# A change to a kernel

A Trainium2 kernel in raw Bass. Each change is traced through the code before it is run; then its result is given, and at the end why.

## The inputs

From the reference program:

~~~python
kernel_name = 'mk_recurrent_d2_jaxref_r8_1ae5a8'
~~~

The reference program's inputs, by name, type and shape:

~~~text
L0_attn_x: float32 [4, 1024, 256]
L0_attn_wq: float32 [256, 256]
L0_attn_wk: float32 [256, 256]
L0_attn_wv: float32 [256, 256]
L0_attn_wo: float32 [256, 256]
L0_ffn_w1: float32 [704, 256]
L0_ffn_w2: float32 [704, 256]
L0_ffn_w3: float32 [256, 704]
L1_attn_W_attn: float32 [256, 768]
L1_attn_b_attn: float32 [768]
L1_attn_W_proj: float32 [256, 256]
L1_attn_b_proj: float32 [256]
L1_ffn_w_gate: float32 [256, 1024]
L1_ffn_w_up: float32 [256, 1024]
L1_ffn_w_down: float32 [1024, 256]
~~~

## The kernel

This version passes the check below. Parts that the changes do not touch are left out, as marked.

~~~python
from contextlib import ExitStack
import concourse.bass as bass
from concourse import mybir
F32 = mybir.dt.float32
F32R = mybir.dt.float32r
BF16 = mybir.dt.bfloat16
ALU = mybir.AluOpType
ACT = mybir.ActivationFunctionType
AX = mybir.AxisListType
P = 128
BANK = 512
B, T, D = 4, 1024, 256
HEADS, DH = 16, 16
KI = D // P
TILES = T // P
HG = 4
GROUPS = HEADS // HG
HC = P // DH
VW = 32
HID = (704, 1024)
EPS_LN = 1e-5
NEG = -1e30
LOWEST = -3e38
SPLITS = 96
# ... lines 25 to 32 stand in the diff
def semaphore(nc, known, name):
    if name not in known:
        known[name] = nc.alloc_semaphore(name)
    return known[name]
def split_weights(nc, name, raw_dram, width, high, low):
    with ExitStack() as ctx:
        raw = ctx.enter_context(nc.sbuf_tensor(f"{name}_raw", [P, width], F32))
        loaded = nc.alloc_semaphore(f"{name}_loaded")
        high_done = nc.alloc_semaphore(f"{name}_high_done")
        low_done = nc.alloc_semaphore(f"{name}_low_done")
        block = ctx.enter_context(nc.Block())
        @block.sync
        def _(sp):
            sp.dma_start(raw[:], raw_dram).then_inc(loaded, 16)
        @block.scalar
        def _(act):
            act.wait_ge(loaded, 16)
            nc.scalar.activation(high, raw[:], ACT.Copy).then_inc(high_done, 1)
        @block.vector
        def _(dve):
            dve.wait_ge(high_done, 1)
            nc.vector.tensor_tensor(low, raw[:], high.bitcast(F32), ALU.subtract).then_inc(low_done, 1)
            dve.wait_ge(low_done, 1)
def ternary_weights(nc, name, raw_dram, width, out, pieces, floor, eps, count, gammas):
    with ExitStack() as ctx:
# ... lines 58 to 68 left out
        half = ctx.enter_context(nc.sbuf_tensor(f"{name}_half", [P, 2, n], F32))
# ... lines 70 to 72 left out
        def _(sp):
            sp.dma_start(raw[:], raw_dram).then_inc(loaded, 16)
        @block.scalar
        def _(act):
# ... lines 77 to 81 left out
        def _(pe):
# ... lines 83 to 85 left out
        def _(dve):
# ... lines 87 to 106 left out
def layer_norm_dve(nc, dve, k, sems, bufs):
    x_loaded, bn_done, stats_done, rstd_done, xn_done, stood_alone, xn_free = sems
# ... lines 109 to 122 left out
        ins = nc.vector.tensor_scalar(xn[:, i], x_in[:, i], mv[:, i, 0:1], rstd[:, i:i + 1],
                                      ALU.subtract, ALU.mult)
    ins.then_inc(xn_done, 1)
def ffn_pass(nc, known, layer, x_dram, g_dram, w_up_parts, w_down_parts, gammas, consts):
    sparse = layer == 1
    NCH = 4 if sparse else 3
# ... lines 129 to 133 left out
    with ExitStack() as ctx:
        def sb(nm, shape, dt):
            return ctx.enter_context(nc.sbuf_tensor(f"f{layer}_{nm}", shape, dt))
        counts = []
        def sem(nm):
            counts.append(semaphore(nc, known, f"ffn_{nm}"))
            return counts[-1]
# ... lines 141 to 159 left out
        ps_xT = ctx.enter_context(nc.psum_tensor(f"f{layer}_ps_xT", [P, KI, BANK], F32))
        ps_down = ctx.enter_context(nc.psum_tensor(f"f{layer}_ps_down", [P, 2, BANK], F32))
        x_loaded, bn_done, stats_done, rstd_done, xn_done = (
            sem("x_loaded"), sem("bn_done"), sem("stats_done"), sem("rstd_done"), sem("xn_done"))
        half_set, stood_alone = sem("half_set"), sem("stood_alone")
        turned, xT_high, xT_ready = sem("turned"), sem("xT_high"), sem("xT_ready")
        gate_full, up_full, gate_taken, hid_done = sem("gate_full"), sem("up_full"), sem("gate_taken"), sem("hid_done")
        mag_done, beats_done, votes_done, kept = sem("mag_done"), sem("beats_done"), sem("votes_done"), sem("kept")
        high_done, low_done = sem("high_done"), sem("low_done")
# ... lines 169 to 175 left out
        def rows(v, k):
            return v[bass.ds(k, 1)].rearrange("o p i d -> p (o i) d")
# ... lines 178 to 199 left out
            def inverse_deviation(k):
                pool.wait_ge(stats_done, BASE + k * 5 + 5)
                nc.gpsimd.tensor_tensor(rstd[:], var_eps[:], minus_half[:], ALU.pow).then_inc(rstd_done, 1)
# ... lines 203 to 352 left out
        def _(pe):
            def turn(k):
                for ki in range(KI):
# ... lines 356 to 358 left out
                    for i in range(BT):
                        ins = nc.tensor.transpose(ps_xT[:, ki, i * P:(i + 1) * P], xn[:, i, ki * P:(ki + 1) * P], ident)
                    ins.then_inc(turned, 1)
            def up(k, half):
                for m in range(NCH):
# ... lines 364 to 367 left out
                    for which, taken, full in ((0, gate_taken, gate_full), (1, hid_done, up_full)):
                        pe.wait_ge(taken, BASE + n - 1)
                        out = ps_up[0:w, 2 * n_par(half, m) + which]
                        for ki in range(KI):
                            for c, (wp, xp) in enumerate(passes):
                                ins = nc.tensor.matmul(out, w_up_parts[wp][:, which, ki, half * NCH + m, 0:w],
                                                       xT[xp][:, ki], start=(ki == 0 and c == 0),
                                                       stop=(ki == KI - 1 and c == len(passes) - 1))
                        ins.then_inc(full, 1)
            def down(k, half):
                q = k * 2 + half
                pe.wait_ge(low_done, BASE + (q + 1) * NCH)
                if half == 0:
                    pe.wait_ge(g_done, BASE + k * 2)
                for i in range(BT):
                    for m in range(NCH):
                        w = MEMB[half * NCH + m]
                        for c, (wp, hp) in enumerate(passes):
                            ins = nc.tensor.matmul(
# ... lines 387 to 391 left out
                ins.then_inc(down_done, 1)
# ... lines 393 to 400 left out
                up(k, 1)
            down(BLOCKS - 1, 0)
            down(BLOCKS - 1, 1)
SLOTS = 48
# ... lines 405 to 417 stand in the diff
        if g < GROUPS - 1 or not last:
            at[g][40] = ("m", (g + 1) % GROUPS)
    for n, item in enumerate(PROJECT[1]):
        at[0][1 + 3 * n] = item
    at[GROUPS - 1].update({36: ("o", 0), 45: ("o", 1)})
    if not last:
        for n, item in enumerate(NORM):
            at[1][(8, 11, 30, 34)[n]] = item
        for n, item in enumerate(PROJECT[0]):
            at[2][(1, 4, 9, 11, 14, 17)[n]] = item
    return at
def is_ahead(item):
    return item[0] == "x" or (item[0] in "qkv" and item[1] == 0) or item == ("m", 0)
def order_of(last):
    at = small_work(last)
    seq = [at[g][n] for g in range(GROUPS) for n in sorted(at[g])]
    return seq + OUTS
FIRST = NORM + PROJECT[0] + [("m", 0)]
PER = len(order_of(False))
def attention_pass(nc, known, layer, x_dram, g_dram, out_dram, stack_dram, w_parts, w_out_parts, gammas, consts, small, s_qscale):
# ... lines 438 to 446 stand in the diff
        def ps(nm, n):
            return ctx.enter_context(nc.psum_tensor(f"a{layer}_{nm}", [P, n, BANK], F32))
        counts = []
        def sem(nm):
            counts.append(semaphore(nc, known, f"att_{nm}"))
            return counts[-1]
# ... lines 453 to 459 left out
        qk = sb("qk", [P, 2, BANK], F32)
        rest = sb("rest", [P, 2, BANK], F32)
        parts = sb("parts", [P, 2, 3, T], BF16)
        q_stack = sb("q_stack", [P, HEADS, T], BF16)
        k_stack = sb("k_stack", [P, HEADS, T], BF16)
        v = sb("v", [P, TILES, HEADS, VW], F32)
        max_in = sb("max_in", [P, 2, 2, HG, TILES], F32)
        max_tmp = sb("max_tmp", [P, 2, HG, TILES], F32)
        max_parts = sb("max_parts", [P, TILES, HG, MAXROWS], BF16)
# ... lines 469 to 475 stand in the diff
        inverse = sb("inverse", [P, BLKS], F32)
# ... lines 477 to 489 stand in the diff
        small_full = sem("small_full")
        xT_high, xT_ready = sem("xT_high"), sem("xT_ready")
        qk_ready, high_done, rest_done, mid_done, low_done = (
            sem("qk_ready"), sem("high_done"), sem("rest_done"), sem("mid_done"), sem("low_done"))
        parts_stored, stack_loaded, v_ready = sem("parts_stored"), sem("stack_loaded"), sem("v_ready")
# ... lines 495 to 513 stand in the diff
        body_at = {key: n for n, key in enumerate(order_of(False))}
        last_at = {key: n for n, key in enumerate(order_of(True))}
        def small_count(section, it, key):
            if section == "first":
                return first_at[key] + 1
            return len(FIRST) + it * PER + (last_at if section == "last" else body_at)[key] + 1
        def group_no(b, g):
            return b * GROUPS + g
        def step_no(b, g, s):
            return group_no(b, g) * len(STEPS) + s
# ... lines 524 to 530 left out
        def _(sp):
            for s in counts:
                sp.sem_inc(s, BASE)
            def load_x(b, u):
                sp.wait_ge(xT_ready, BASE + (b * 2 + u) * KI)
                sp.dma_start(x_in[:], rows(x_half, b * 2 + u)).then_inc(x_loaded, 16)
            def stack(b, c):
                sp.wait_ge(low_done, BASE + (b * KI + c) * 4 + 4)
                sp.wait_ge(stack_loaded, BASE + (b * KI + c - 1) * 192)
                sp.dma_start(stack_dram[c].rearrange("q w p t -> p q w t"), parts[:]).then_inc(parts_stored, 16)
                sp.wait_ge(parts_stored, BASE + (b * KI + c + 1) * 16)
                sp.wait_ge(pv_done, BASE + step_no(b - 1, 2 * c + 1, len(STEPS) - 1) + 1)
                for s in range(SPLITS // DH):
                    for dst, w, which in ((q_stack, 0, Q_PARTS[s]), (k_stack, 1, K_PARTS[s])):
                        sp.dma_start(dst[s * DH:(s + 1) * DH, c * HC:(c + 1) * HC, :],
                                     stack_dram[c, w, which].rearrange("(h d) t -> d h t", d=DH)).then_inc(stack_loaded, 16)
            def load_max(b, g):
                sp.wait_ge(maxT_ready, BASE + group_no(b, g) + 1)
# ... lines 549 to 565 stand in the diff
                    load_x(b + 1, 1)
                load_max(b, 2)
                if more:
                    stack(b + 1, 0)
# ... lines 570 to 576 stand in the diff
            load_max(0, 0)
            with sp.Fori(0, B - 1) as b:
                sequence(b, True)
            sequence(B - 1, False)
            sp.wait_ge(out_stored, BASE + B * 64)
        @block.gpsimd
        def _(pool):
# ... lines 584 to 586 left out
            pool.wait_ge(const_set, BASE + CONSTS_SET - 1)
            nc.gpsimd.memset(k_stack[SPLITS:SPLITS + MAXROWS], 1.0).then_inc(const_set, 1)
            pool.wait_ge(const_set, BASE + CONSTS_SET)
# ... lines 590 to 606 stand in the diff
                pool.wait_ge(maxT_ready, BASE + gn)
                pool.sem_inc(stood_alone, 1)
                top = max_parts[:].rearrange("p i h w -> p h i w")
                nc.gpsimd.tensor_copy(top[:, :, :, 0], max_tmp[:, 0]).then_inc(max_step, 1)
                pool.wait_ge(max_step, BASE + gn * 4 + 2)
                nc.gpsimd.tensor_tensor(max_tmp[:, 1], max_tmp[:, 0], top[:, :, :, 0], ALU.subtract).then_inc(max_step, 1)
                pool.wait_ge(max_step, BASE + gn * 4 + 3)
                pool.sem_inc(stood_alone, 1)
                nc.gpsimd.tensor_copy(top[:, :, :, 1], max_tmp[:, 1]).then_inc(max_step, 1)
                pool.wait_ge(max_step, BASE + gn * 4 + 4)
                nc.gpsimd.tensor_tensor(top[:, :, :, 2], max_tmp[:, 1], top[:, :, :, 1], ALU.subtract).then_inc(max_split, 1)
            def normalise(b, g, t):
                no = group_no(b, g) * 2 + t
                pool.wait_ge(inverted, BASE + no + 1)
                pool.wait_ge(turned_back, BASE + (b * KI + g // 2) * 2 + t - 1)
                nc.gpsimd.tensor_tensor(pair[:, t, :, g % 2], turned[:, :, 0:DH],
                                        inverse[:].unsqueeze(2).broadcast_to([P, BLKS, DH]),
                                        ALU.mult).then_inc(pair_done, 1)
            def low_attention(b, c, t):
                no = (b * KI + c) * 2 + t
                pool.wait_ge(attn_high, BASE + no + 1)
                cols = slice(t * BANK, (t + 1) * BANK)
                nc.gpsimd.tensor_tensor(attn[1][:, c, cols], attn_raw[:], attn[0][:, c, cols].bitcast(F32),
# ... lines 630 to 681 stand in the diff
                act.wait_ge(small_full, BASE + small_count(sec, it, ("x", u, ki)))
                nc.scalar.activation(xT[0][:, ki, u * BANK:(u + 1) * BANK], ps_small[:, 0],
                                     ACT.Copy).then_inc(xT_high, 1)
            def take_qk(sec, it, b, what, c, u):
                n = (2 if what == "k" else 0) + u
                no = (b * KI + c) * 4 + n
                act.wait_ge(small_full, BASE + small_count(sec, it, (what, c, u)))
                act.wait_ge(rest_done, BASE + no - 1)
                scale, bias = 1.0, 0.0
                if what == "q":
                    scale = s_qscale if layer == 0 else DH ** -0.5
# ... lines 693 to 700 stand in the diff
                act.wait_ge(const_set, BASE + CONSTS_SET)
                dst = v[:, u * HT:(u + 1) * HT, c * HC:(c + 1) * HC, 0:DH]
                src = ps_small[:, 0].rearrange("p (i h d) -> p i h d", i=HT, d=DH)
                nc.scalar.activation(dst, src, ACT.Copy).then_inc(v_ready, 1)
            def take_max(sec, it, b, g):
                act.wait_ge(small_full, BASE + small_count(sec, it, ("m", g)))
                act.wait_ge(maxT_loaded, BASE + group_no(b, g) * 64)
                src = ps_small[0:HG * MAXROWS, 0].bitcast(BF16)
                nc.scalar.activation(maxT[:], src, ACT.Copy).then_inc(maxT_ready, 1)
            def high_attention(b, c, t):
                act.wait_ge(turned_back, BASE + (b * KI + c) * 2 + t + 1)
                act.wait_ge(s_done, BASE + b * 4)
                nc.scalar.activation(attn[0][:, c, t * BANK:(t + 1) * BANK], attn_raw[:], ACT.Copy).then_inc(attn_high, 1)
            def exponential(b, g, n):
                s, h = n // HG, n % HG
# ... lines 716 to 722 stand in the diff
                at = small_work(last)
                for g in range(GROUPS):
# ... lines 725 to 730 stand in the diff
                        if n == HIGH_SLOT - BEHIND and g == 2:
                            high_attention(b, 0, 1)
                high_attention(b, 1, 1)
            def small_item(sec, it, key, b):
                kind = key[0]
                if kind == "x":
                    take_xT(sec, it, b, key[1], key[2])
                elif kind in "qk":
                    take_qk(sec, it, b, kind, key[1], key[2])
                elif kind == "v" and not biased:
                    take_v(sec, it, b, key[1], key[2])
                elif kind == "m":
# ... lines 743 to 755 stand in the diff
            ln_bufs = (x_in, x_in, bn, mv, var_eps, rstd)
            def norm(b, u):
                free = (xT_ready, (b * 2 + u) * KI)
                layer_norm_dve(nc, dve, b * 2 + u, ln_sems + (free,), ln_bufs)
            def low_xT(sec, it, b, u, ki):
                no = (b * 2 + u) * KI + ki
                dve.wait_ge(xT_high, BASE + no + 1)
# ... lines 763 to 777 stand in the diff
                dst = v[:, u * HT:(u + 1) * HT, c * HC:(c + 1) * HC, 0:DH]
                src = ps_small[:, 0].rearrange("p (i h d) -> p i h d", i=HT, d=DH)
                for i in range(HT):
                    bias = small[:, S_VB + c * P:S_VB + (c + 1) * P].rearrange("p (h d) -> p h d", d=DH)
                    ins = nc.vector.tensor_tensor(dst[:, i], src[:, i], bias, ALU.add)
                ins.then_inc(v_ready, 1)
            def maximum(b, g, tile):
                no = group_no(b, g) * SLOTS + tile
                h, (i, piece) = tile // 12, PIECES[tile % 12]
                w = min((i + 1) * P - piece * BANK, BANK)
                if tile == 0:
                    dve.wait_ge(neg_step, BASE + group_no(b, g) - 1)
                dve.wait_ge(max_full, BASE + no + 1)
                out = max_in[:, g % 2, piece, h, i:i + 1]
                src = ps_max[:, tile % NM, 0:w]
                if i * P < (piece + 1) * BANK:
                    dve.sem_inc(stood_alone, 1)
                    nc.vector.tensor_tensor_reduce(junk[:, tile % NM, 0:w], src, mask_add[:, BANK - w:BANK], 1.0, LOWEST,
                                                   ALU.add, ALU.max, out).then_inc(max_taken, 1)
                else:
                    nc.vector.tensor_reduce(out, src, AX.X, ALU.max).then_inc(max_taken, 1)
            def negate_max(b, g):
                gn = group_no(b, g)
                dve.wait_ge(max_taken, BASE + (gn + 1) * SLOTS)
                dve.wait_ge(max_split, BASE + gn)
                nc.vector.scalar_tensor_tensor(max_tmp[:, 1], max_in[:, g % 2, 0], 1.0, max_in[:, g % 2, 1],
                                               ALU.mult, ALU.max).then_inc(neg_step, 1)
                dve.wait_ge(neg_step, BASE + gn + 1)
                nc.vector.tensor_scalar(max_tmp[:, 0], max_tmp[:, 1], -1.0, None, ALU.mult).then_inc(max_step, 1)
            def turn(b, g, t):
# ... lines 808 to 814 stand in the diff
                dve.wait_ge(pair_done, BASE + group_no(b, 2 * c + 1) * 2 + t + 1)
                dve.wait_ge(attn_ready, BASE + (b * KI + c) * 2 + t)
                nc.vector.transpose(attn_raw[:], pair[:, t].rearrange("p k e d -> p (k e d)")).then_inc(turned_back, 1)
            def scale_out(sec, it, b, i):
                no = b * 4 + i
                dve.wait_ge(small_full, BASE + small_count(sec, it, ("o", i)))
                dve.wait_ge(gated, BASE + no - 1)
                out = s_scaled[:, i % 2]
                if biased:
                    bias = small[:, S_PB:S_PB + D]
                    for j in range(2):
                        ins = nc.vector.tensor_tensor(out[:, j * D:(j + 1) * D], ps_small[:, 0, j * D:(j + 1) * D],
                                                      bias, ALU.add)
                    ins.then_inc(s_done, 1)
                else:
                    nc.vector.tensor_scalar(out, ps_small[:, 0], gammas[:, 5:6], None, ALU.mult).then_inc(s_done, 1)
            def small_item(sec, it, key, b):
# ... lines 832 to 839 stand in the diff
                    scale_out(sec, it, b, key[1])
            def sequence(sec, b, last):
                at = small_work(last)
                for g in range(GROUPS):
                    for n in range(SLOTS):
                        if not last and g == 1 and n in NORM_SLOTS:
                            norm(b + 1, NORM_SLOTS.index(n))
                        if n in at[g]:
                            small_item(sec, b, at[g][n], b + 1 if is_ahead(at[g][n]) else b)
                        if n == TURN_SLOT:
                            turn(b, g, 0)
                        if n == BACK_SLOT and g % 2:
                            turn_back(b, g // 2, 0)
                        if n == TURN_SLOT - BEHIND and g:
                            turn(b, g - 1, 1)
                        if n == BACK_SLOT - BEHIND and g == 2:
                            turn_back(b, 0, 1)
                        ahead, mg, tile = lead_tile(g, n)
                        if last and ahead:
                            continue
                        maximum(b + ahead, mg, tile)
                        if tile == SLOTS - 1:
                            negate_max(b + ahead, mg)
                turn(b, GROUPS - 1, 1)
                turn_back(b, 1, 1)
                for _, i in OUTS:
                    scale_out(sec, b, b, i)
# ... lines 867 to 879 left out
            sequence("last", B - 1, True)
        @block.tensor
        def _(pe):
            out = ps_small[:, 0]
            def taken(item, b):
                kind = item[0]
# ... lines 886 to 892 stand in the diff
                    return maxT_ready, group_no(b, item[1]) + 1
                return s_done, b * 4 + item[1] + 1
            def project(b, what, c, u):
                pe.wait_ge(xT_ready, BASE + (b + 1) * 2 * KI)
                for ki in range(KI):
                    for n, (wp, xp) in enumerate(passes):
                        ins = nc.tensor.matmul(out, w_parts[wp][:, "qk".index(what), ki, c * P:(c + 1) * P],
                                               xT[xp][:, ki, u * BANK:(u + 1) * BANK],
                                               start=(ki == 0 and n == 0), stop=(ki == KI - 1 and n == len(passes) - 1))
                ins.then_inc(small_full, 1)
            def values(c, u):
                for i in range(HT):
                    tile = slice((u * HT + i) * P, (u * HT + i + 1) * P)
                    for ki in range(KI):
                        for n, (wp, xp) in enumerate(passes):
                            ins = nc.tensor.matmul(out[:, i * P:(i + 1) * P], xT[xp][:, ki, tile],
# ... lines 909 to 911 left out
                ins.then_inc(small_full, 1)
            def turn_x(b, u, ki):
                pe.wait_ge(xn_done, BASE + b * 2 + u + 1)
                for i in range(HT):
                    ins = nc.tensor.transpose(out[:, i * P:(i + 1) * P], x_in[:, i, ki * P:(ki + 1) * P], ident)
                ins.then_inc(small_full, 1)
            def turn_max(b, g):
                pe.wait_ge(max_split, BASE + group_no(b, g) + 1)
                to = out[0:HG * MAXROWS].bitcast(BF16)
                for i in range(TILES):
                    ins = nc.tensor.transpose(to[:, i * P:(i + 1) * P],
                                              max_parts[:, i].rearrange("p h w -> p (h w)"), ident_b[:])
                ins.then_inc(small_full, 1)
            def project_out(b, i):
                pe.wait_ge(attn_ready, BASE + (b * KI + KI - 1) * 2 + i // 2 + 1)
                for j in range(2):
                    tile = slice((2 * i + j) * P, (2 * i + j + 1) * P)
                    for c in range(KI):
                        for n, (wp, ap) in enumerate(passes):
                            ins = nc.tensor.matmul(out[:, j * D:(j + 1) * D], attn[ap][:, c, tile], w_out_parts[wp][:, c],
                                                   start=(c == 0 and n == 0),
                                                   stop=(c == KI - 1 and n == len(passes) - 1))
                ins.then_inc(small_full, 1)
            def small_item(item, b, before):
# ... lines 936 to 938 left out
                kind = item[0]
# ... lines 940 to 949 left out
            def max_tile(b, g, tile):
                no = group_no(b, g) * SLOTS + tile
# ... lines 952 to 956 left out
                pe.wait_ge(max_taken, BASE + no - NM + 1)
                nc.tensor.matmul(ps_max[:, tile % NM, 0:w], q_stack[0:SPLITS, head, i * P:(i + 1) * P],
                                 k_stack[0:SPLITS, head, piece * BANK:piece * BANK + w],
                                 start=True, stop=True).then_inc(max_full, 1)
            def scores(b, g, n):
                s, h = n // HG, n % HG
# ... lines 963 to 992 stand in the diff
                before = [(("o", 3), b - 1), (("m", 0), b)]
                for g in range(GROUPS):
                    for n in range(SLOTS):
                        if n in at[g]:
                            item = at[g][n]
                            bb = b + 1 if is_ahead(item) else b
# ... lines 999 to 1013 stand in the diff
            pe.wait_ge(dve_set, BASE + 3)
            pe.wait_ge(const_set, BASE + CONSTS_SET)
            before = []
            for item in FIRST[:-1]:
                small_item(item, 0, before)
                before = [(item, 0)]
# ... lines 1020 to 1027 left out
def build(nc, x, consts_dram, small_dram, a0_w, a0_wo, f0_up, f0_down, a1_w, a1_wo, f1_up, f1_down, out):
    known = {}
    g_dram = nc.dram_tensor("gate", [B * T, D], F32).ap()
    x1_dram = nc.dram_tensor("x_after_layer_0", [B * T, D], F32).ap()
    stack_dram = nc.dram_tensor("qk_parts", [KI, 2, 3, P, T], BF16).ap()
    with ExitStack() as ctx:
        consts = ctx.enter_context(nc.sbuf_tensor("consts", [P, C_END], F32))
        small = ctx.enter_context(nc.sbuf_tensor("small", [P, S_END], F32))
        gammas = ctx.enter_context(nc.sbuf_tensor("gammas", [P, 8], F32))
        with ExitStack() as c0:
# ... lines 1038 to 1041 left out
            def _(sp):
                sp.dma_start(consts[:], consts_dram).then_inc(loaded, 16)
                sp.dma_start(small[:], small_dram).then_inc(loaded, 16)
            @block.vector
            def _(dve):
                dve.wait_ge(loaded, 32)
                q_bias = small[:, S_QB:S_QB + KI]
                nc.vector.tensor_scalar(q_bias, q_bias, DH ** -0.5, None, ALU.mult).then_inc(bias_scaled, 1)
# ... lines 1050 to 1070 left out
        with nc.Block() as block:
            @block.sync
            def _(sp):
# ... lines 1074 to 1090 left out
def scales(nc, gammas):
    with ExitStack() as ctx:
# ... lines 1093 to 1095 left out
        def _(dve):
            nc.vector.tensor_scalar(gammas[:, 4:5], gammas[:, 0:1], gammas[:, 1:2], DH ** -0.5,
                                    ALU.mult, ALU.mult).then_inc(made, 1)
            nc.vector.tensor_scalar(gammas[:, 5:6], gammas[:, 2:3], gammas[:, 3:4], None,
                                    ALU.mult).then_inc(made, 1)
            dve.wait_ge(made, 2)
def laid_out(inputs):
# ... lines 1103 to 1109 left out
        return np.stack([by_row(w) for w in ws], 1)
# ... lines 1111 to 1115 left out
        return k.reshape(P, KI, 2, P, 4).transpose(0, 1, 2, 4, 3).reshape(P, KI, 8 * P)
    f1 = np.stack([fours(f[n]) for n in ("L1_ffn_w_gate", "L1_ffn_w_up")], 1)
    f1d = f["L1_ffn_w_down"].reshape(2, P, 4, D).transpose(1, 0, 2, 3)
    wa, ba = f["L1_attn_W_attn"], f["L1_attn_b_attn"]
# ... lines 1120 to 1127 stand in the diff
    small[:, S_VB:S_VB + D] = ba[None, 2 * D:]
    small[:, S_PB:S_PB + D] = f["L1_attn_b_proj"][None]
    def rows(a):
        return np.ascontiguousarray(a.reshape(P, -1))
    return {
        "x": f["L0_attn_x"].reshape(B * T, D), "consts": consts, "small": small,
# ... lines 1134 to 1153 left out
~~~

## The check

Each version is built for the chip and then run in the instruction-level simulator with its race detector on. The run must end, and the outputs must be finite and agree with the reference within bounds. A version can fail by a data race, a semaphore race, a deadlock, NaN or inf, wrong values, a read of memory that it has not written, or a refusal by the build. The simulator fills memory that was never written with NaN and refuses most reads of bytes that still belong to an earlier tile.

## Change 1, to the kernel above

~~~diff
--- before.py
+++ after.py
@@ -25,8 +25,8 @@
 MAXROWS = 3
 Q_PARTS = (0, 0, 0, 1, 1, 2)
 K_PARTS = (0, 1, 2, 0, 1, 0)
-C_IDENT, C_TRI, C_MAXMASK = 0, 128, 256
-C_END = C_MAXMASK + BANK
+C_IDENT, C_MAXMASK = 0, 128
+C_END = C_MAXMASK + P
 S_QB, S_KB, S_VB, S_PB = 0, KI, 2 * KI, 2 * KI + D
 S_END = 2 * KI + 2 * D
 BASE = 512
@@ -405,13 +405,17 @@
 LEAD = 12
 NORM_SLOTS = (1, 13)
 CONSTS_SET = 4
-STEPS = [(0, j) for j in range(4)] + [(1, j) for j in range(8)]
-PIECES = [(i, 0) for i in range(4)] + [(i, c) for i in range(4, 8) for c in range(2)]
+STEPS = [(0, j) for j in (0, 3, 1, 2)] + [(1, j) for j in (0, 7, 1, 6, 2, 5, 3, 4)]
+DIAGONAL = [s for s, (t, j) in enumerate(STEPS) if j * P >= t * BANK]
+PIECES = [(0, 0), (4, 0), (1, 0), (5, 0), (2, 0), (6, 0), (4, 1), (7, 0), (5, 1), (3, 0), (6, 1), (7, 1)]
 PROJECT = [[("q", c, 0), ("q", c, 1), ("k", c, 0), ("k", c, 1), ("v", c, 0), ("v", c, 1)] for c in range(KI)]
 NORM = [("x", u, ki) for u in range(2) for ki in range(KI)]
 OUTS = [("o", 2), ("o", 3)]
-TURN_SLOT, BACK_SLOT, HIGH_SLOT = 21, 25, 28
+TURN_SLOT, BACK_SLOT, HIGH_SLOT = 22, 26, 29
 BEHIND = 16
+WEIGH_LAG = 6
+SPLIT_MAX_SLOT = 36
+PART_SLOTS = ((4, 7, 10, 13), (5, 8, 13, 15))
 def small_work(last):
     at = [dict() for _ in range(GROUPS)]
     for g in range(GROUPS):
@@ -438,9 +442,9 @@
     biased = layer == 1
     passes = [(0, 0), (0, 1)] + ([(1, 0)] if len(w_parts) == 2 else [])
     HT = TILES // 2
-    RP = 8
+    RP = 12
     BLKS = BANK // VW
-    NE, NM = 3, 2
+    NE, NM = 3, 3
     with ExitStack() as ctx:
         def sb(nm, shape, dt):
             return ctx.enter_context(nc.sbuf_tensor(f"a{layer}_{nm}", shape, dt))
@@ -469,7 +473,6 @@
         maxT = sb("maxT", [HG * MAXROWS, T], BF16)
         junk = sb("junk", [P, NM, BANK], BF16)
         mask_add = sb("mask_add", [P, BANK], BF16)
-        tri = sb("tri", [P, P], BF16)
         ident_b = sb("ident_b", [P, P], BF16)
         probs = sb("probs", [P, RP, BANK], F32)
         turned = sb("turned", [P, BLKS, VW], F32)
@@ -477,13 +480,13 @@
         pair = sb("pair", [P, 2, BLKS, 2, DH], F32)
         attn_raw = sb("attn_raw", [P, BANK], F32)
         attn = [sb(f"attn{i}", [P, KI, T], F32R) for i in range(2)]
-        x_old = sb("x_old", [P, TILES, D], F32)
-        g_in = sb("g_in", [P, TILES, D], F32)
+        x_old = sb("x_old", [P, 4, D], F32)
+        g_in = sb("g_in", [P, 4, D], F32)
         s_scaled = sb("s_scaled", [P, 2, 2 * D], F32)
         ps_exp = ps("ps_exp", NE)
         ps_max = ps("ps_max", NM)
         ps_small = ps("ps_small", 1)
-        ps_pv = ps("ps_pv", 2)
+        ps_pv = ps("ps_pv", 1)
         x_loaded, bn_done, stats_done, rstd_done, xn_done = (
             sem("x_loaded"), sem("bn_done"), sem("stats_done"), sem("rstd_done"), sem("xn_done"))
         const_set, dve_set, stood_alone = sem("const_set"), sem("dve_set"), sem("stood_alone")
@@ -495,19 +498,23 @@
         max_full, max_taken = sem("max_full"), sem("max_taken")
         neg_step = sem("neg_step")
         max_step, max_split, maxT_ready, maxT_loaded = sem("max_step"), sem("max_split"), sem("maxT_ready"), sem("maxT_loaded")
+        masked = sem("masked")
         exp_full, exp_done, pv_done = sem("exp_full"), sem("exp_done"), sem("pv_done")
         pv_turned, inverted, pair_done, turned_back = sem("pv_turned"), sem("inverted"), sem("pair_done"), sem("turned_back")
         attn_high, attn_ready = sem("attn_high"), sem("attn_ready")
-        ends_loaded, s_done, gated, x_added, out_stored = (
-            sem("ends_loaded"), sem("s_done"), sem("gated"), sem("x_added"), sem("out_stored"))
+        ends_loaded = [sem("ends_loaded_even"), sem("ends_loaded_odd")]
+        s_done, gated, x_added, out_stored = (
+            sem("s_done"), sem("gated"), sem("x_added"), sem("out_stored"))
         block = ctx.enter_context(nc.Block())
         ident = consts[:, C_IDENT:C_IDENT + P]
         x_half = x_dram.rearrange("(k i p) d -> k p i d", i=HT, p=P)
-        x_all = x_dram.rearrange("(k i p) d -> k p i d", i=TILES, p=P)
-        g_all = g_dram.rearrange("(k i p) d -> k p i d", i=TILES, p=P)
+        x_pair = x_dram.rearrange("(k i p) d -> k p i d", i=2, p=P)
+        g_pair = g_dram.rearrange("(k i p) d -> k p i d", i=2, p=P)
         out_pair = out_dram.rearrange("(k i p) d -> k p i d", i=2, p=P)
         def rows(view, k):
             return view[bass.ds(k, 1)].rearrange("o p i d -> p (o i) d")
+        def pair_of(buf, i):
+            return buf[:, 2 * (i % 2):2 * (i % 2) + 2]
         def flat(ap):
             return ap.rearrange("p i d -> p (i d)")
         first_at = {key: n for n, key in enumerate(FIRST)}
@@ -549,17 +556,17 @@
                 for h in range(HG):
                     sp.dma_start(q_stack[SPLITS:SPLITS + MAXROWS, g * HG + h, :],
                                  maxT[h * MAXROWS:(h + 1) * MAXROWS, :]).then_inc(maxT_loaded, 16)
-            def load_ends(b):
-                sp.wait_ge(out_stored, BASE + b * 64)
-                sp.dma_start(x_old[:], rows(x_all, b)).then_inc(ends_loaded, 16)
-                sp.dma_start(g_in[:], rows(g_all, b)).then_inc(ends_loaded, 16)
-            def store_ends(b):
-                for i in range(4):
-                    sp.wait_ge(x_added, BASE + b * 4 + i + 1)
-                    sp.dma_start(rows(out_pair, b * 4 + i), x_old[:, 2 * i:2 * i + 2]).then_inc(out_stored, 16)
+            def load_ends(b, i):
+                sp.wait_ge(out_stored, BASE + (b * 4 + i - 1) * 16)
+                sp.dma_start(pair_of(x_old, i), rows(x_pair, b * 4 + i)).then_inc(ends_loaded[i % 2], 16)
+                sp.dma_start(pair_of(g_in, i), rows(g_pair, b * 4 + i)).then_inc(ends_loaded[i % 2], 16)
+            def store_ends(b, i):
+                sp.wait_ge(x_added, BASE + b * 4 + i + 1)
+                sp.dma_start(rows(out_pair, b * 4 + i), pair_of(x_old, i)).then_inc(out_stored, 16)
             def sequence(b, more):
                 stack(b, 1)
-                load_ends(b)
+                load_ends(b, 0)
+                load_ends(b, 1)
                 load_max(b, 1)
                 if more:
                     load_x(b + 1, 0)
@@ -570,7 +577,10 @@
                 load_max(b, 3)
                 if more:
                     load_max(b + 1, 0)
-                store_ends(b)
+                for i in range(4):
+                    store_ends(b, i)
+                    if i < 2:
+                        load_ends(b, i + 2)
             load_x(0, 0)
             load_x(0, 1)
             stack(0, 0)
@@ -590,17 +600,27 @@
             def inverse_deviation(b, u):
                 pool.wait_ge(stats_done, BASE + (b * 2 + u) * 5 + 5)
                 nc.gpsimd.tensor_tensor(rstd[:], var_eps[:], minus_half[:], ALU.pow).then_inc(rstd_done, 1)
-            def split(b, c, pieces=range(4)):
-                for n in pieces:
-                    no = (b * KI + c) * 4 + n
-                    pool.wait_ge(high_done, BASE + no + 1)
-                    pool.wait_ge(low_done, BASE + no - 1)
-                    w, cols = n // 2, slice((n % 2) * BANK, (n % 2 + 1) * BANK)
-                    nc.gpsimd.tensor_tensor(rest[:, n % 2], qk[:, n % 2], parts[:, w, 0, cols],
-                                            ALU.subtract).then_inc(rest_done, 1)
-                    pool.wait_ge(mid_done, BASE + no + 1)
-                    nc.gpsimd.tensor_tensor(parts[:, w, 2, cols], rest[:, n % 2], parts[:, w, 1, cols],
-                                            ALU.subtract).then_inc(low_done, 1)
+            def rest_of(b, c, n):
+                no = (b * KI + c) * 4 + n
+                w, cols = n // 2, slice((n % 2) * BANK, (n % 2 + 1) * BANK)
+                pool.wait_ge(high_done, BASE + no + 1)
+                pool.wait_ge(low_done, BASE + no - 1)
+                nc.gpsimd.tensor_tensor(rest[:, n % 2], qk[:, n % 2], parts[:, w, 0, cols],
+                                        ALU.subtract).then_inc(rest_done, 1)
+            def low_part(b, c, n):
+                no = (b * KI + c) * 4 + n
+                w, cols = n // 2, slice((n % 2) * BANK, (n % 2 + 1) * BANK)
+                pool.wait_ge(mid_done, BASE + no + 1)
+                nc.gpsimd.tensor_tensor(parts[:, w, 2, cols], rest[:, n % 2], parts[:, w, 1, cols],
+                                        ALU.subtract).then_inc(low_done, 1)
+            zero = pool.to_reg(0.0)
+            def mask(b, g, s):
+                at = s * HG % RP
+                pool.wait_ge(exp_done, BASE + step_no(b, g, s) * HG + HG)
+                pool.sem_inc(stood_alone, 1)
+                block_ = probs[:, at:at + HG, 0:P]
+                nc.gpsimd.affine_select(block_, block_, [[0, HG], [1, P]], ALU.is_ge, zero, base=0,
+                                        channel_multiplier=-1).then_inc(masked, 1)
             def split_max(b, g):
                 gn = group_no(b, g)
                 pool.wait_ge(max_step, BASE + gn * 4 + 1)
@@ -630,52 +650,50 @@
                                         ALU.subtract).then_inc(attn_ready, 1)
             def add(b, i):
                 no = b * 4 + i
-                pool.wait_ge(ends_loaded, BASE + (b + 1) * 32)
+                pool.wait_ge(ends_loaded[i % 2], BASE + (b * 2 + i // 2 + 1) * 32)
                 pool.wait_ge(s_done, BASE + no + 1)
-                pair = slice(2 * i, 2 * i + 2)
-                nc.gpsimd.tensor_tensor(flat(g_in[:, pair]), s_scaled[:, i % 2], flat(g_in[:, pair]),
-                                        ALU.mult).then_inc(gated, 1)
+                gate, new = flat(pair_of(g_in, i)), flat(pair_of(x_old, i))
+                nc.gpsimd.tensor_tensor(gate, s_scaled[:, i % 2], gate, ALU.mult).then_inc(gated, 1)
                 pool.wait_ge(gated, BASE + no + 1)
-                nc.gpsimd.tensor_tensor(flat(x_old[:, pair]), flat(g_in[:, pair]), flat(x_old[:, pair]),
-                                        ALU.add).then_inc(x_added, 1)
-            def sequence(b, more):
-                split(b, 1)
-                normalise(b, 0, 0)
-                split_max(b, 1)
-                if more:
-                    inverse_deviation(b + 1, 0)
-                normalise(b, 0, 1)
-                if more:
-                    inverse_deviation(b + 1, 1)
-                normalise(b, 1, 0)
-                low_attention(b, 0, 0)
-                split_max(b, 2)
-                if more:
-                    split(b + 1, 0, (0, 1))
-                normalise(b, 1, 1)
-                if more:
-                    split(b + 1, 0, (2, 3))
-                low_attention(b, 0, 1)
-                normalise(b, 2, 0)
-                split_max(b, 3)
-                normalise(b, 2, 1)
-                normalise(b, 3, 0)
-                low_attention(b, 1, 0)
-                if more:
-                    split_max(b + 1, 0)
-                add(b, 0)
-                add(b, 1)
-                normalise(b, 3, 1)
+                nc.gpsimd.tensor_tensor(new, gate, new, ALU.add).then_inc(x_added, 1)
+            def sequence(b, last):
+                at = small_work(last)
+                for g in range(GROUPS):
+                    for n in range(SLOTS):
+                        if not last and g == 1 and n in NORM_SLOTS:
+                            inverse_deviation(b + 1, NORM_SLOTS.index(n))
+                        if n == TURN_SLOT:
+                            normalise(b, g, 0)
+                        if n == TURN_SLOT - BEHIND and g:
+                            normalise(b, g - 1, 1)
+                        if n in at[g] and at[g][n][0] in "qk":
+                            kind, c, u = at[g][n]
+                            rest_of(b + 1 - c, c, (2 if kind == "k" else 0) + u)
+                        if g in (0, 2) and n in PART_SLOTS[g // 2] and not (g == 2 and last):
+                            low_part(b + g // 2, 1 - g // 2, PART_SLOTS[g // 2].index(n))
+                        if n == HIGH_SLOT and g % 2:
+                            low_attention(b, g // 2, 0)
+                        if n == HIGH_SLOT - BEHIND and g == 2:
+                            low_attention(b, 0, 1)
+                        if n == SPLIT_MAX_SLOT and not (last and g == GROUPS - 1):
+                            split_max(b + (g + 1) // GROUPS, (g + 1) % GROUPS)
+                        if n in at[g] and at[g][n][0] == "o":
+                            add(b, at[g][n][1])
+                        if n % HG == HG - 1 and n // HG in DIAGONAL:
+                            mask(b, g, n // HG)
+                normalise(b, GROUPS - 1, 1)
                 low_attention(b, 1, 1)
-                add(b, 2)
-                add(b, 3)
+                for _, i in OUTS:
+                    add(b, i)
             inverse_deviation(0, 0)
             inverse_deviation(0, 1)
-            split(0, 0)
+            for n in range(4):
+                rest_of(0, 0, n)
+                low_part(0, 0, n)
             split_max(0, 0)
             with pool.Fori(0, B - 1) as b:
-                sequence(b, True)
-            sequence(B - 1, False)
+                sequence(b, False)
+            sequence(B - 1, True)
         @block.scalar
         def _(act):
             def take_xT(sec, it, b, u, ki):
@@ -693,8 +711,17 @@
                 if biased:
                     at = (S_QB if what == "q" else S_KB) + c
                     bias = small[:, at:at + 1]
-                func = ACT.Identity
-                nc.scalar.activation(qk[:, n % 2], ps_small[:, 0], func, scale=scale, bias=bias).then_inc(qk_ready, 1)
+                nc.scalar.activation(qk[:, n % 2], ps_small[:, 0], ACT.Identity, scale=scale, bias=bias).then_inc(qk_ready, 1)
+                w, cols = n // 2, slice((n % 2) * BANK, (n % 2 + 1) * BANK)
+                act.wait_ge(parts_stored, BASE + (b * KI + c) * 16)
+                act.wait_ge(qk_ready, BASE + no + 1)
+                nc.scalar.activation(parts[:, w, 0, cols], ps_small[:, 0], ACT.Identity, scale=scale,
+                                     bias=bias).then_inc(high_done, 1)
+            def middle_part(b, c, n):
+                no = (b * KI + c) * 4 + n
+                w, cols = n // 2, slice((n % 2) * BANK, (n % 2 + 1) * BANK)
+                act.wait_ge(rest_done, BASE + no + 1)
+                nc.scalar.activation(parts[:, w, 1, cols], rest[:, n % 2], ACT.Copy).then_inc(mid_done, 1)
             def take_v(sec, it, b, c, u):
                 act.wait_ge(small_full, BASE + small_count(sec, it, ("v", c, u)))
                 act.wait_ge(pv_done, BASE + step_no(b - 1, 2 * c + 1, len(STEPS) - 1) + 1)
@@ -716,7 +743,7 @@
                 no = step_no(b, g, s) * HG + h
                 _, w = width(*STEPS[s])
                 act.wait_ge(exp_full, BASE + no + 1)
-                act.wait_ge(pv_done, BASE + step_no(b, g, s) - 1)
+                act.wait_ge(pv_done, BASE + step_no(b, g, s) + 1 - RP // HG)
                 nc.scalar.activation(probs[:, n % RP, 0:w], ps_exp[:, n % NE, 0:w], ACT.Exp).then_inc(exp_done, 1)
             def sequence(sec, b, last):
                 more = not last
@@ -725,6 +752,8 @@
                     for n in range(SLOTS):
                         if n in at[g]:
                             small_item(sec, b, at[g][n], b + 1 if is_ahead(at[g][n]) else b)
+                        if g in (0, 2) and n in PART_SLOTS[g // 2] and not (g == 2 and last):
+                            middle_part(b + g // 2, 1 - g // 2, PART_SLOTS[g // 2].index(n))
                         exponential(b, g, n)
                         if n == HIGH_SLOT and g % 2:
                             high_attention(b, g // 2, 0)
@@ -743,13 +772,15 @@
                     take_max(sec, it, b, key[1])
             for key in FIRST:
                 small_item("first", 0, key, 0)
+                if key[0] in "qk":
+                    middle_part(0, 0, (2 if key[0] == "k" else 0) + key[2])
             with act.Fori(0, B - 1) as b:
                 sequence("body", b, False)
             sequence("last", B - 1, True)
         @block.vector
         def _(dve):
-            nc.vector.tensor_copy(mask_add[:], consts[:, C_MAXMASK:C_MAXMASK + BANK]).then_inc(dve_set, 1)
-            nc.vector.tensor_copy(tri[:], consts[:, C_TRI:C_TRI + P]).then_inc(dve_set, 1)
+            nc.vector.memset(mask_add[:, 0:BANK - P], 0.0).then_inc(dve_set, 1)
+            nc.vector.tensor_copy(mask_add[:, BANK - P:BANK], consts[:, C_MAXMASK:C_MAXMASK + P]).then_inc(dve_set, 1)
             nc.vector.tensor_copy(ident_b[:], ident).then_inc(dve_set, 1)
             dve.wait_ge(const_set, BASE + CONSTS_SET)
             ln_sems = (x_loaded, bn_done, stats_done, rstd_done, xn_done, stood_alone)
@@ -763,15 +794,6 @@
                 cols = slice(u * BANK, (u + 1) * BANK)
                 nc.vector.tensor_tensor(xT[1][:, ki, cols], ps_small[:, 0], xT[0][:, ki, cols].bitcast(F32),
                                         ALU.subtract).then_inc(xT_ready, 1)
-            def split(b, what, c, u):
-                n = (2 if what == "k" else 0) + u
-                no = (b * KI + c) * 4 + n
-                w, cols = n // 2, slice((n % 2) * BANK, (n % 2 + 1) * BANK)
-                dve.wait_ge(qk_ready, BASE + no + 1)
-                dve.wait_ge(parts_stored, BASE + (b * KI + c) * 16)
-                nc.vector.tensor_copy(parts[:, w, 0, cols], qk[:, n % 2]).then_inc(high_done, 1)
-                dve.wait_ge(rest_done, BASE + no + 1)
-                nc.vector.tensor_copy(parts[:, w, 1, cols], rest[:, n % 2]).then_inc(mid_done, 1)
             def take_v(sec, it, b, c, u):
                 dve.wait_ge(small_full, BASE + small_count(sec, it, ("v", c, u)))
                 dve.wait_ge(pv_done, BASE + step_no(b - 1, 2 * c + 1, len(STEPS) - 1) + 1)
@@ -808,7 +830,7 @@
                 no = group_no(b, g) * 2 + t
                 dve.wait_ge(pv_done, BASE + step_no(b, g, 3 if t == 0 else 11) + 1)
                 dve.wait_ge(pair_done, BASE + no)
-                nc.vector.transpose(turned[:].rearrange("p k c -> p (k c)"), ps_pv[:, t]).then_inc(pv_turned, 1)
+                nc.vector.transpose(turned[:].rearrange("p k c -> p (k c)"), ps_pv[:, 0]).then_inc(pv_turned, 1)
                 dve.wait_ge(pv_turned, BASE + no + 1)
                 nc.vector.reciprocal(inverse[:], turned[:, :, DH]).then_inc(inverted, 1)
             def turn_back(b, c, t):
@@ -832,8 +854,6 @@
                 kind = key[0]
                 if kind == "x":
                     low_xT(sec, it, b, key[1], key[2])
-                elif kind in "qk":
-                    split(b, kind, key[1], key[2])
                 elif kind == "v" and biased:
                     take_v(sec, it, b, key[1], key[2])
                 elif kind == "o":
@@ -886,7 +906,7 @@
                 if kind == "x":
                     return xT_ready, (b * 2 + item[1]) * KI + item[2] + 1
                 if kind in "qk":
-                    return qk_ready, (b * KI + item[1]) * 4 + (2 if kind == "k" else 0) + item[2] + 1
+                    return high_done, (b * KI + item[1]) * 4 + (2 if kind == "k" else 0) + item[2] + 1
                 if kind == "v":
                     return v_ready, (b * KI + item[1]) * 2 + item[2] + 1
                 if kind == "m":
@@ -963,30 +983,29 @@
                 t, j = STEPS[s]
                 head = g * HG + h
                 q0, w = width(t, j)
-                diagonal = q0 == j * P
                 no = step_no(b, g, s) * HG + h
                 if n == 0:
                     pe.wait_ge(maxT_loaded, BASE + (group_no(b, g) + 1) * 64)
                 pe.wait_ge(exp_done, BASE + no - NE + 1)
                 rows_ = SPLITS + MAXROWS
-                ins = nc.tensor.matmul(ps_exp[:, n % NE, 0:w], k_stack[0:rows_, head, j * P:(j + 1) * P],
-                                       q_stack[0:rows_, head, q0:q0 + w], start=True, stop=not diagonal)
-                if diagonal:
-                    ins = nc.tensor.matmul(ps_exp[:, n % NE, 0:P], ident_b[:], tri[:], start=False, stop=True)
-                ins.then_inc(exp_full, 1)
+                nc.tensor.matmul(ps_exp[:, n % NE, 0:w], k_stack[0:rows_, head, j * P:(j + 1) * P],
+                                 q_stack[0:rows_, head, q0:q0 + w], start=True, stop=True).then_inc(exp_full, 1)
             def weigh(b, g, s):
                 t, j = STEPS[s]
                 q0, w = width(t, j)
-                last_j = 3 if t == 0 else 7
-                pe.wait_ge(exp_done, BASE + step_no(b, g, s) * HG + HG)
-                if j == 0:
-                    pe.wait_ge(pv_turned, BASE + group_no(b, g) * 2 + t - 1)
+                first, last = s in (0, 4), s in (3, len(STEPS) - 1)
+                if s in DIAGONAL:
+                    pe.wait_ge(masked, BASE + group_no(b, g) * len(DIAGONAL) + DIAGONAL.index(s) + 1)
+                else:
+                    pe.wait_ge(exp_done, BASE + step_no(b, g, s) * HG + HG)
+                if first:
+                    pe.wait_ge(pv_turned, BASE + group_no(b, g) * 2 + t)
                     if t == 0:
                         pe.wait_ge(v_ready, BASE + (b * KI + g // 2 + 1) * 2)
                 for h in range(HG):
-                    ins = nc.tensor.matmul(ps_pv[h * VW:(h + 1) * VW, t, q0 - t * BANK:q0 - t * BANK + w],
+                    ins = nc.tensor.matmul(ps_pv[h * VW:(h + 1) * VW, 0, q0 - t * BANK:q0 - t * BANK + w],
                                            v[:, j, g * HG + h], probs[:, (s * HG + h) % RP, 0:w],
-                                           start=(j == 0), stop=(j == last_j))
+                                           start=first, stop=last)
                 ins.then_inc(pv_done, 1)
             def sequence(b, last):
                 at = small_work(last)
@@ -999,15 +1018,14 @@
                             small_item(item, bb, before)
                             before = [(item, bb)]
                         scores(b, g, n)
-                        if n % HG == HG - 1:
-                            if n >= HG:
-                                weigh(b, g, n // HG - 1)
-                            elif g:
-                                weigh(b, g - 1, len(STEPS) - 1)
+                        behind = n - WEIGH_LAG - (HG - 1)
+                        if behind % HG == 0 and (behind >= 0 or g):
+                            weigh(b, g if behind >= 0 else g - 1, behind // HG % len(STEPS))
                         ahead, mg, tile = lead_tile(g, n)
                         if not (last and ahead):
                             max_tile(b + ahead, mg, tile)
-                weigh(b, GROUPS - 1, len(STEPS) - 1)
+                for n in range(WEIGH_LAG // HG, -1, -1):
+                    weigh(b, GROUPS - 1, len(STEPS) - 1 - n)
                 for item in OUTS:
                     small_item(item, b, before)
                     before = [(item, b)]
@@ -1120,8 +1138,7 @@
     consts = np.zeros((P, C_END), np.float32)
     p, c = np.arange(P)[:, None], np.arange(P)[None, :]
     consts[:, C_IDENT:C_IDENT + P] = p == c
-    consts[:, C_TRI:C_TRI + P] = np.where(p > c, NEG, 0.0)
-    consts[:, C_MAXMASK + BANK - P:C_END] = np.where(c > p, NEG, 0.0)
+    consts[:, C_MAXMASK:C_END] = np.where(c > p, NEG, 0.0)
     small = np.zeros((P, S_END), ba.dtype)
     small[:, S_QB:S_QB + KI] = ba[0:D].reshape(KI, P).T
     small[:, S_KB:S_KB + KI] = ba[D:2 * D].reshape(KI, P).T
~~~

### Trace

1. Hunks in order.
 - Constants: `C_TRI` removed, `C_MAXMASK` becomes 128 columns. `STEPS`, `PIECES` and slot numbers change; `DIAGONAL`, `WEIGH_LAG`, `SPLIT_MAX_SLOT`, `PART_SLOTS` are added.
 - `RP` 8 to 12, `NM` 2 to 3, `ps_pv` one bank. `tri` removed; `x_old`, `g_in` halve.
 - Semaphores: `masked` added, `ends_loaded` split into even and odd; pair views added.
 - SP: `load_ends` and `store_ends` work per pair.
 - Pool: `rest_of`, `low_part`, `mask`, a slot-driven `sequence`.
 - ACT: high and middle parts. DVE: mask setup, `split` removed, `turn` reads bank 0.
 - PE: `qk` release by `high_done`, no additive mask, new `weigh` schedule.
 - Host constants follow the columns.

2. Space. PSUM is `NE` 3 + `NM` 3 + 1 + 1 = 8 banks, exactly the eight the Trainium skill's PSUM page gives. SBUF per partition: `probs` +8192 bytes, `junk` +1024, `x_old` and `g_in` -8192 together, `tri` -256, `consts` -2048. The net falls. Space closes.

3. Mask setup. `mask_add[:, 0:384]` is zeroed and 384:512 copied from 128 constant columns. Three `dve_set` increments remain and PE waits `BASE + 3` before the first matmul, so `max_full` orders the reads.

4. Does the reordered accumulation start correctly? t=0 runs j=0,3,1,2; t=1 runs 0,7,1,6,2,5,3,4. Both first steps, s=0 and s=4, have j=0, so by the use in `weigh` they cover 512 columns from q0 = t*512. `first` is true on just these. Every later narrower step adds where bits are set. That closes.

5. Causal mask. `DIAGONAL` is s = 0,1,2,3,5,7,9,11, eight entries. In `probs` the partition is the key and the column the query; the select keeps -p + c >= 0. At s=11, `at` = 44 % 12 = 8, the same slots `(s * HG + h) % RP` that `weigh` reads. The wait for 8 per group plus index + 1 matches the pool's issue order. Unmasked scores may exceed the causal maximum before `exp`; the select discards them, and nothing printed shows overflow.

6. Ring reuse. `exponential` waits `pv_done` for step - 2, so step s-3 is finished; three steps of four slots fill `RP` = 12. Group length 48 is divisible by 12 and by 3, so `ps_max` rotation also holds, with `max_taken` at no - 2.

7. `weigh` slots. Step s is issued at n = 4s + 9: s=0 at 9, s=3 at 21, s=9 at 45. For the next group, n=1 gives -8 // 4 % 12 = 10 and n=5 gives 11. The tail issues 10 then 11. No step is lost or doubled.

8. Can one `ps_pv` bank collide? s=4 at slot 25 waits `pv_turned >= BASE + 2*group + 1`; DVE turns t=0 at slot 22 after step 3 from slot 21. Step 0 at slot 9 waits `2*group`; the t=1 turn is at DVE slot 6 after PE slot 5. Reads and writes alternate under semaphores. No cycle: the pool masks step 3 at slot 15, before its slot 22 wait.

9. Split of q and k. ACT writes `qk`, waits `qk_ready`, then reads `ps_small` again for the high part; PE is released only by `high_done`. The removed DVE `parts_stored` wait reappears on ACT. In group 2 the items are at 1,4,9,11 and parts at 5,8,13,15: rest n=2 at 9 needs low n=0 from 5, and n=3 at 11 needs low n=1 from 8. In group 0 rest n=2 at 7 needs low n=0 from 4. The prologue alternates rest and low on the pool, take and middle on ACT. Closed.

10. Pool queue ordering. `split_max` at 36 follows `negate_max` at DVE slot 35 and precedes PE's `m` item at 40. `low_attention` at 29 follows the ACT slot, which needs DVE `turn_back` 26 and pool `normalise` 22. `add(b,0)` at 36 needs PE's `o` item, satisfied by slot 29. `add(b,2)` needs `load_ends(b,2)`, which needs only the first store. No deadlock appears.

11. Loads of the ends. Even pairs 0 and 2 have their own semaphore: `add` waits (2b + i//2 + 1)*32. For i=2, load 2 is issued only after store 0, itself after `add(b,0)` waited, so counts are full. Both parities close.

12. Stores. All use one `out_stored`. Trip b=0: `store_ends(0,0)`, then `load_ends(0,2)` waits BASE + 16 with one store issued, full. `store_ends(0,1)`, then `load_ends(0,3)` waits BASE + 32 with two issued, full. Then `store_ends(0,2)` and `store_ends(0,3)` follow with no completion wait between them.

13. Trip b=1: `load_ends(1,0)` waits `BASE + (4 + 0 - 1) * 16` = BASE + 48, but four stores, worth 64, have been issued. The load overwrites `pair_of(x_old, 0)`, read by store (0,2). Can store (0,3) supply increments 33 to 48? Its only gate is `x_added`, so yes. The Trainium skill's DMA page says completion is not FIFO per issuing engine, and warns that two in-flight DMAs sharing one semaphore can satisfy a wait before the older has landed.

14. Does something else prove store (0,2) complete? Between them SP runs `stack(1, 1)`, which waits `low_done`, `stack_loaded`, `parts_stored` and `pv_done`; none follows from a store's completion. The final `out_stored` wait is at the end, and no other printed wait names `out_stored`. Before the change the load waited for the full b*64. `load_ends(1,1)` waits 64, too late to protect the first. The pattern repeats at b=2 (BASE + 112 of 128) and b=3.

15. Comparison with the retained `stack_loaded` wait one stack behind: there PE had already waited for that older count before producing what SP waits for, so it is implied complete. `out_stored` has no such consumer. The suspicion stays open.

16. Forecast. Arithmetic, masking, slots and space are expected to hold. The first fault met is the BASE + 48 wait, which increments from store 2 or store 3 can meet; in time the store would likely be long finished, so values would stay right, but the ordering is missing. A semaphore race is the likelier report, with a data race on `x_old` as its shadow. A checker treating one queue's DMAs as ordered would let it pass.

Verdict before the run: it fails with a semaphore race (chance of passing: 30 in 100).

### Result

The version passed the check.

## Why change 1 passed

A near version failed with a semaphore race:

~~~text
SemaphoreRace: Pool (I-2206) waits for semaphore $187 att_ends_loaded >= 928, which can be met by SP (I-1354) (incremented it to 912), SP (I-1355) (incremented it to 928) and also by SP (I-1357) (incremented it to 944), SP (I-1358) (incremented it to 960): on hardware the wait may pass after either.
~~~

From that version to this one:

~~~diff
--- before.py
+++ after.py
@@ -503,6 +503,7 @@
         pv_turned, inverted, pair_done, turned_back = sem("pv_turned"), sem("inverted"), sem("pair_done"), sem("turned_back")
         attn_high, attn_ready = sem("attn_high"), sem("attn_ready")
-        ends_loaded, s_done, gated, x_added, out_stored = (
-            sem("ends_loaded"), sem("s_done"), sem("gated"), sem("x_added"), sem("out_stored"))
+        ends_loaded = [sem("ends_loaded_even"), sem("ends_loaded_odd")]
+        s_done, gated, x_added, out_stored = (
+            sem("s_done"), sem("gated"), sem("x_added"), sem("out_stored"))
         block = ctx.enter_context(nc.Block())
         ident = consts[:, C_IDENT:C_IDENT + P]
@@ -558,6 +559,6 @@
             def load_ends(b, i):
                 sp.wait_ge(out_stored, BASE + (b * 4 + i - 1) * 16)
-                sp.dma_start(pair_of(x_old, i), rows(x_pair, b * 4 + i)).then_inc(ends_loaded, 16)
-                sp.dma_start(pair_of(g_in, i), rows(g_pair, b * 4 + i)).then_inc(ends_loaded, 16)
+                sp.dma_start(pair_of(x_old, i), rows(x_pair, b * 4 + i)).then_inc(ends_loaded[i % 2], 16)
+                sp.dma_start(pair_of(g_in, i), rows(g_pair, b * 4 + i)).then_inc(ends_loaded[i % 2], 16)
             def store_ends(b, i):
                 sp.wait_ge(x_added, BASE + b * 4 + i + 1)
@@ -650,5 +651,5 @@
             def add(b, i):
                 no = b * 4 + i
-                pool.wait_ge(ends_loaded, BASE + (no + 1) * 32)
+                pool.wait_ge(ends_loaded[i % 2], BASE + (b * 2 + i // 2 + 1) * 32)
                 pool.wait_ge(s_done, BASE + no + 1)
                 gate, new = flat(pair_of(g_in, i)), flat(pair_of(x_old, i))
~~~

The weakest place is the ends pipeline on SP. The near version let `load_ends(b, 0)` and `load_ends(b, 1)` increment one `ends_loaded`. Its message fits b = 3: Pool waits for 928 (512 + 13*32), the loads of pair 0 bring 912 and 928, those of pair 1 bring 944 and 960, and nothing makes pair 0 land first.

Now `ends_loaded[i % 2]` separates them. Pair 2 shares the even semaphore, but its load follows store 0, which waits `x_added`, and `add(b, 0)` has by then passed its full wait. The odd side is alike.

The shared `out_stored` is closed too. For b = 1 the wait is BASE + 48 with 64 issued. Before it, `stack(1, 1)` issues the `parts[:]` DMA and waits `sp.wait_ge(parts_stored, BASE + (b * KI + c + 1) * 16)`. The DMA page of the Trainium skill states that a semaphore increment lands only after every earlier write of its SDMA engine, across queues. Both transfers have 128 partitions outermost, so all 16 engines take part. The full count therefore proves both earlier stores landed. The rule is the skill page's; that the detector credits the same order is likely, as no message names `out_stored`.

On a chip. No chip run of this version is shown, and a pass in the simulator leaves that open.

The trace in hindsight. Step 14 went wrong. It listed the waits in `stack(1, 1)` and said that "none follows from a store's completion". It looked only for a wait naming `out_stored`, and did not ask what the later full count of `parts_stored` proves. The printed order is `store_ends(b, i)` at the end of one trip, then `stack(b, 1)` with its DMA and full wait, then `load_ends(b, 0)`. Step 13 took from the DMA page that completion is not FIFO, but not the strongly ordered increment that the same passage gives, and the passage's counterexample is a later k = 1 DMA; here k is 16. Steps 15 and 16 inherited the error. Step 11, which closed the two parities, was right and met the near version's fault. The counts in steps 2 and 6 to 9 hold on recount.

To carry over. When DMAs in flight that one engine issued, as SP here, share a semaphore and a partial count is waited for, check whether a later DMA of the same issuing engine, over all 16 DMA engines like the earlier ones, has been waited for in full between them, since its increments land after every earlier write of each DMA engine.
